# A change to a kernel

A Trainium2 kernel in raw Bass. Each change is traced through the code before it is run; then its result is given, and at the end why.

## The inputs

From the reference program:

~~~python
kernel_name = 'mk_xattn_ffn_d2_seqx_r4_cd0e2e'
~~~

The reference program's inputs, by name, type and shape:

~~~text
x: float32 [16, 256, 256]
itok_S_0_31: int32 [256]
ctx_1024: float32 [16, 256, 256]
mask_1x1xSxS2_fk1: float32 [1, 1, 256, 256]
L0_ffn_w_red: float32 [256, 16]
L0_ffn_wg: float32 [8, 16]
L0_ffn_W1: float32 [8, 256, 512]
L0_ffn_b1: float32 [8, 512]
L0_ffn_W2: float32 [8, 512, 256]
L0_ffn_b2: float32 [8, 256]
L1_xattn_Wq: float32 [256, 256]
L1_xattn_bq: float32 [256]
L1_xattn_Wk: float32 [256, 256]
L1_xattn_bk: float32 [256]
L1_xattn_Wv: float32 [256, 256]
L1_xattn_bv: float32 [256]
L1_xattn_Wo: float32 [256, 256]
L1_xattn_bo: float32 [256]
L1_ffn_gate_w: float32 [1024, 256]
L1_ffn_up_w: float32 [1024, 256]
L1_ffn_down_w: float32 [256, 1024]
L1_ffn_s_in: float32 [1]
L1_ffn_s_in_down: float32 [1]
~~~

## The kernel

This version passes the check below. Parts that the changes do not touch are left out, as marked.

~~~python
from contextlib import ExitStack
import numpy as np
import concourse.bass as bass
from concourse import mybir
ALU = mybir.AluOpType
ACT = mybir.ActivationFunctionType
AX = mybir.AxisListType
F32 = mybir.dt.float32
BF16 = mybir.dt.bfloat16
F16 = mybir.dt.float16
I32 = mybir.dt.int32
I16 = mybir.dt.int16
U32 = mybir.dt.uint32
P = 128
# ... lines 15 to 26 left out
class Steps:
    def __init__(self, eng, sem):
        self.eng, self.sem, self.n, self.i, self.per, self.start = eng, sem, 0, None, 0, 0
# ... lines 30 to 35 left out
    def put(self, ins):
        ins.then_inc(self.sem, 1)
        self.n += 1
        return self.n
    def need(self, n=None):
        n = self.n if n is None else n
        self.eng.wait_ge(self.sem, n if self.i is None else self.i * self.per + n)
# ... lines 43 to 45 left out
def two_layers_kernel(nc, x, itok, ctxT, ctxO, mask, w_redT, wgT, W1, b1, W2, b2,
                      WqT, bq, WkT, bk, WvT, bv, bvc, WoT, bo, gate_w, up_w, down_w, s_in, s_in_down, out):
    NT, D = x.shape
    NB, S = ctxT.shape[1], ctxT.shape[3]
    DC = D // P
    E1 = NB
# ... lines 52 to 56 left out
    JS = P // NB
    JU = JS // 2
    PU = P // 2
    NCH = -(-((S + E1 * (JU - 1)) // JU) // 2)
    NCH = -(-NCH // 2) * 2
    NG = -(-NCH // 4)
    NIX = 4 * NG + 8
# ... lines 64 to 81 left out
    XB = NB + 1
# ... lines 83 to 87 left out
    with es:
        def sb(name, shape, dt=F32, stack=es):
            return stack.enter_context(nc.sbuf_tensor(name, shape, dt))
        def sem(name):
            return es.enter_context(nc.semaphore(name))
        def sem2(name):
            return [sem(f"{name}{h}") for h in range(2)]
        bank = [es.enter_context(nc.psum_tensor(f"bank{i}", [P, 512], F32)) for i in range(2)]
# ... lines 96 to 98 left out
        ident = sb("ident", [P, P])
        identb = sb("identb", [P, P], BF16)
        ones = sb("ones", [P, P])
        before = sb("before", [P, P])
        iota_c = sb("iota_c", [P, P])
        iota_r = sb("iota_r", [P, 1])
        iota_ri = sb("iota_ri", [P, 1], I32)
        onesb = sb("onesb", [P, P], BF16)
        beforeb = sb("beforeb", [P, P], BF16)
        jslot = sb("jslot", [P, JS, NB])
# ... lines 109 to 114 left out
        CW = S + 2 * E2
# ... lines 116 to 126 left out
        maskS = sb("maskS", [P, 2, S])
# ... lines 128 to 130 left out
        boundc = sb("boundc", [P, 5])
        boundm = sb("boundm", [10, 1])
        mrow = sb("mrow", [P, 3, 2])
        flag = sb("flag", [1, 1], I32)
        ea = ExitStack()
        W1s = sb("W1s", [P, E2, DC, H2], F32, ea)
        W2s = sb("W2s", [P, E2, HC2, D], F32, ea)
        b1s = sb("b1s", [P, E2, H2], F32, ea)
        b2s = sb("b2s", [P, E2, D], F32, ea)
        itoki = sb("itoki", [P, 2], I32, ea)
        itf = sb("itf", [P, 2], F32, ea)
        neg = sb("neg", [P, 2], F32, ea)
        ohs = sb("ohs", [P, 2, E1], F32, ea)
        chki = sb("chki", [E1, 1], I32, ea)
        chkf = sb("chkf", [E1, 1], F32, ea)
        chkb = sb("chkb", [E1, P], F32, ea)
        cse = sb("cse", [P, 2, E1], F32, ea)
        posq = sb("posq", [P, 2, E1], F32, ea)
        pos1 = sb("pos1", [P, 2], F32, ea)
        pos1i = sb("pos1i", [P, 4], I32, ea)
        pos1f = sb("pos1f", [P, 4], F32, ea)
        sp1 = sb("sp1", [P, 2], F32, ea)
        lmat = sb("lmat", [P, 2, P], F32, ea)
        rmat = sb("rmat", [P, 2, NIX], F32, ea)
        pm16i = sb("pm16i", [P, 1], I32, ea)
        pmS = sb("pmS", [P, 1], F32, ea)
        valid = sb("valid", [P, NIX], F32, ea)
        inv = sb("inv", [P, NIX], F32, ea)
        idxf = sb("idxf", [P, NIX], F32, ea)
        idxu = sb("idxu", [P, NIX], U32, ea)
        nid1 = sb("nid1", [P, NIX], F32, ea)
        ecmp = W2s[0:1, E2 - 2:E2].rearrange("p e c d -> p (e c d)")[:, 0:2 * NIX * E1].rearrange("p (n e) -> p n e", e=E1)
        ecf = sb("ecf", [1, 2 * NIX], F32, ea)
        eci = sb("eci", [1, 2 * NIX], I32, ea)
        wredT_s = sb("wredT_s", [GR, D], F32, ea)
        wgT_s = sb("wgT_s", [GR, E2], F32, ea)
        wg2 = sb("wg2", [GR, E2], F32, ea)
        rnorm = sb("rnorm", [P, 2, E2], F32, ea)
        NXG = 4
        wmean = sb("wmean", [GR, 2], F32, ea)
        gwp = sb("gwp", [P, DC, 32], F32, ea)
        xg = [sb(f"xg{h}", [P, 4, D], F32, ea) for h in range(NXG)]
        bcmp = sb("bcmp", [1, 2, NSX, E2], F32, ea)
        row = [sb(f"row{h}", [P, 4, ROWW], F32, ea) for h in range(3)]
        xn0 = sb("xn0", [P, 4, D], F32, ea)
        xts = sb("xts", [P, 2, 4, DC, P], F32, ea)
        xt = xts[:, 0]
        bst = sb("bst", [P, 2, 4, 6], F32, ea)
        mv = sb("mv", [P, 3, 4, 2], F32, ea)
        rs = sb("rs", [P, 2, 4], F32, ea)
        nmr = sb("nmr", [P, 2, 4], F32, ea)
        lgt = sb("lgt", [P, 4, 2 * E2], F32, ea)
        ohb = sb("ohb", [P, 4, E2], BF16, ea)
        m8 = sb("m8", [P, 4, 8], F32, ea)
        i8 = sb("i8", [P, 4, 8], U32, ea)
        amf = sb("amf", [P, 4], F32, ea)
        oh = sb("oh", [P, 4, E2], F32, ea)
        cnt = sb("cnt", [P, E2], F32, ea)
        pq = sb("pq", [P, 4, E2], F32, ea)
        pf = sb("pf", [P, 4], F32, ea)
        pi = sb("pi", [P, 3, 4], U32, ea)
        zi = sb("zi", [1, E2], I32, ea)
        nck = sb("nck", [P, 4, E2], F32, ea)
        ncki = sb("ncki", [P, E2], I32, ea)
        bt = sb("bt", [1, 4, NSX], F32, ea)
        b_row = sb("b_row", [1, NSX], I32, ea)
        b_exp = sb("b_exp", [1, NSX], I32, ea)
        hid = sb("hid", [P, 4, H2], F32, ea)
        xz = [hid[:].rearrange("p u h -> p (u h)").rearrange("p (u z c t) -> p u z c t", u=4, z=2, c=DC),
              xts[:].rearrange("p k u c t -> p (k u c t)").rearrange("p (u z c t) -> p u z c t", u=4, z=2, c=DC)]
        ctxN = W1s[:].rearrange("p e c h -> p (e c h)").rearrange("p (e c d) -> p e c d", e=NB, c=DC)
        hidT = sb("hidT", [P, 2, HC2, P], F32, ea)
        gexT = hidT[:].rearrange("p k c t -> p k (c t)")
        lmx = sb("lmx", [P, 4], F32, ea)
        dl = sb("dl", [P, 4, E2], F32, ea)
        th = sb("th", [P, 4, E2], F32, ea)
        num = sb("num", [P, 4, E2], F32, ea)
        den = sb("den", [P, 4, E2], F32, ea)
# ... lines 209 to 214 stand in the diff
        X2 = sb("X2", [P, NXT, XW], F32, ec)
        st2 = sb("st2", [P, NXT, 6], F32, ec)
        mv2 = sb("mv2", [P, NXT, 2], F32, ec)
        sd2 = sb("sd2", [P, NXT], F32, ec)
        rs2 = sb("rs2", [P, NXT], F32, ec)
        nm2 = sb("nm2", [P, NXT], F32, ec)
        gmx = sb("gmx", [P, 12], F32, ec)
        gT = sb("gT", [P, DC, FF], BF16, ec)
        uT = sb("uT", [P, DC, FF], BF16, ec)
        dT = sb("dT", [P, FT, D], BF16, ec)
        ec2 = ExitStack()
        wq = sb("wq", [P, 3 * FT * D], BF16, ec2)
        wblk = sb("wblk", [P, 6, NWB], F32, ec2)
        wt = sb("wt", [P, 3 * FT * D // SLOTS], F32, ec2)
        wb1 = sb("wb1", [P, 3 * FT * D // SLOTS], F16, ec2)
        xn3 = sb("xn3", [P, 2, D], F32, ec2)
        xt3 = sb("xt3", [P, DC, S], F32, ec2)
        ctxo = sb("ctxo", [P, D], F32, ec2)
        ctxoT = sb("ctxoT", [P, DC, P], F32, ec2)
        fo = sb("fo", [P, 2, D], F32, ec2)
        ec2.close()
        NQ = 2 * FF
        hh = [sb(f"hh{h}", [P, NQ], F32, ec) for h in range(2)]
        hf = sb("hf", [P, 2 * NQ], F16, ec)
        hq = [sb(f"hq{h}", [P, NQ], BF16, ec) for h in range(2)]
        sb("room", [P, 384], F32, ec)
        wblkb = sb("wblkb", [P, NWB], BF16, ec)
        rsum = sb("rsum", [P, NH], F32, ec)
        xqT = sb("xqT", [P, 4, DC, P], BF16, ec)
        sb("gap", [P, 176], F32, ec)
        wraw = sb("wraw", [P, 3, FT * D], F32, ec)
# ... lines 246 to 248 left out
        cb = sb("cb", [P, DC, S], F32, eg)
        QT = sb("QT", [P, DC, S], F32, eg)
        KB = sb("KB", [P, DC, HG * S], F32, eg)
        V = sb("V", [P, 2, NH * VW], F32, eg)
        sm = sb("sm", [P, 2, 4, S], F32, eg)
# ... lines 254 to 259 left out
        nQT = [sb(f"nQT{h}", [P, DC, S], F32, en) for h in range(2)]
        nKB = [sb(f"nKB{h}", [P, DC, 2 * KW], F32, en) for h in range(2)]
        own2 = sb("own2", [P, 2], F32, en)
        nVB = [sb(f"nVB{h}", [P, NH // 2, 2 * VW], F32, en) for h in range(2)]
        nS = [sb(f"nS{h}", [P, NH, KW], F32, en) for h in range(2)]
        nM = [sb(f"nM{h}", [P, NH], F32, en) for h in range(2)]
        nC = [sb(f"nC{h}", [P, D], F32, en) for h in range(2)]
        nPT = [sb(f"nPT{h}", [P, 4, 2 * P], F32, en) for h in range(2)]
        en.close()
        sil = sb("sil", [P, 2, FF], F32, ec)
        hqT = sb("hqT", [P, 2, FT, P], BF16, ec)
        yo = sb("yo", [P, 2, 2, D], F32, ec)
        ec.close()
        row_parts = [slice(1, 3), slice(3, 9), slice(9, NTILE + 1)]
        done_parts = [slice(1, 9), slice(9, NTILE - 3), slice(NTILE - 3, NTILE + 1)]
        spare = ctxs[:].rearrange("p e c s -> p (e c s)")
        def carve(o, n, dt):
            return spare[:, o:o + n].bitcast(dt)
        NBX, NBH = 4 * D // BLOCK, 2 * NQ // BLOCK
        absx = [carve(0, 2 * D, BF16), carve(7424, 2 * D, BF16)]
        absh = carve(512, NQ, BF16)
        x4s = [x4[:].rearrange("p u d -> p (u d)"), spare[:, 6400:6400 + 4 * D]]
        xb = [carve(7936, 2 * D, BF16), carve(8448, 2 * D, BF16)]
        hb = wraw[:, 0, :].bitcast(BF16)
        halfx = [carve(4352, 256, BF16), carve(4608, 128, BF16), carve(4736, 64, BF16)]
        halfh = [carve(2560, 1024, BF16), carve(3584, 512, BF16), carve(4096, 256, BF16)]
        big, sc16 = carve(4800, 160, BF16), carve(4960, 160, F16)
        sc32, scb = carve(5120, 320, F32), carve(5440, 160, BF16)
        xf = carve(5600, 2 * D, F16)
        inv16 = carve(6112, 160, F16)
        def top(a):
            return a.bitcast(BF16).rearrange("p (n t) -> p n t", t=2)[:, :, 1]
        scored, turned = quad[:, :, 0:2 * P], quad[:, :, 2 * P:4 * P]
        s_const, s_itok, s_w, s_gatew, s_zero0 = sem("s_const"), sem("s_itok"), sem("s_w"), sem("s_gatew"), sem("s_zero0")
# ... lines 294 to 299 stand in the diff
        s_cen, s_gw, s_gwc, s_get, s_gex, s_eci, s_wm, s_wp = [
            sem(n) for n in ("s_cen", "s_gw", "s_gwc", "s_get", "s_gex", "s_eci", "s_wm", "s_wp")]
        s_mm, s_x1, s_oh, s_rk, s_pos = sem("s_mm"), sem("s_x1"), sem("s_oh"), sem("s_rk"), sem("s_pos")
        s_ziv, s_zd, s_btab = sem("s_ziv"), sem("s_zd"), sem("s_btab")
        s_ld, s_sc2 = [[sem(f"{n}{k}") for k in range(3)] for n in ("s_ld", "s_sc2")]
        s_dl, s_th, s_xb, s_tb, s_xtb = sem("s_dl"), sem("s_th"), sem("s_xb"), sem("s_tb"), sem("s_xtb")
        s_h1, s_hb, s_ge, s_ht, s_hte, s_o, s_ot, s_x2 = (sem("s_h1"), sem("s_hb"), sem("s_ge"), sem("s_ht"), sem("s_hte"),
                                                          sem("s_o"), sem("s_ot"), sem("s_x2"))
        s_bdone = sem("s_bdone")
        s_rsc, s_rb, s_rbt = sem("s_rsc"), sem("s_rb"), sem("s_rbt")
        s_idle = sem("s_idle")
        s_cw, s_kbz = sem("s_cw"), sem("s_kbz")
        s_cx = [sem(f"s_cx{k}") for k in range(3)]
        s_csd = sem("s_csd")
        s_cb, s_cxn, s_ct, s_cxt, s_ck, s_cke, s_cq, s_cqe, s_cv, s_cve = [
            sem(n) for n in ("s_cb", "s_cxn", "s_ct", "s_cxt", "s_ck", "s_cke", "s_cq", "s_cqe", "s_cv", "s_cve")]
        s_S, s_sub, s_exp, s_pT, s_pTe, s_pv, s_cn, s_cT, s_cTe, s_wo, s_fin = [
            sem(n) for n in ("s_S", "s_sub", "s_exp", "s_pT", "s_pTe", "s_pv", "s_cn", "s_cT", "s_cTe", "s_wo", "s_fin")]
        s_add = sem("s_add")
        s_cdone = sem("s_cdone")
        s_wr = sem("s_wr")
        s_ctx, s_bnd, s_bndT, s_flag, s_vg, s_vn = [sem(n) for n in ("s_ctx", "s_bnd", "s_bndT", "s_flag", "s_vg", "s_vn")]
        n_cb, n_xn, n_ct, n_xt, n_kv, n_kb, n_q, n_qe = [sem(n) for n in ("n_cb", "n_xn", "n_ct", "n_xt", "n_kv", "n_kb", "n_q", "n_qe")]
        n_kc, n_va, n_bo = s_cke, s_cve, s_wo
        n_S, n_add, n_fo, n_sub, n_exp, n_pT, n_pTe, n_pv = [sem(n) for n in ("n_S", "n_add", "n_fo", "n_sub", "n_exp", "n_pT", "n_pTe", "n_pv")]
        n_cn, n_cT, n_cTe, n_wo, n_fin = [sem(n) for n in ("n_cn", "n_cT", "n_cTe", "n_wo", "n_fin")]
        s_wl, s_wq, s_wT, s_wTe = [sem(n) for n in ("s_wl", "s_wq", "s_wT", "s_wTe")]
        s_dst, s_dsd, s_xq, s_xqT, s_xqe, s_gm, s_um, s_sil, s_hq, s_hT, s_hTe, s_dn, s_y = [
            sem(n) for n in ("s_dst", "s_dsd", "s_xq", "s_xqT", "s_xqe", "s_gm", "s_um", "s_sil", "s_hq", "s_hT", "s_hTe",
                             "s_dn", "s_y")]
        s_h, s_gs, s_nm2, s_x4 = sem("s_h"), sem("s_gs"), sem("s_nm2"), sem("s_x4")
        s_ax, s_ah = sem("s_ax"), sem("s_ah")
        s_out = sem2("s_out")
# ... lines 333 to 338 stand in the diff
            def load_expert(e):
                sp.dma_start(W1s[:, bass.ds(e, 1)], W1[:, bass.ds(e, 1)]).then_inc(s_w, 16)
                sp.dma_start(W2s[:, bass.ds(e, 1)], W2[:, bass.ds(e, 1)]).then_inc(s_w, 16)
            sp.dma_start(itoki[:], itok).then_inc(s_itok, 16)
            sp.dma_start(wredT_s[:], w_redT).then_inc(s_gatew, 16)
            sp.dma_start(wgT_s[:], wgT).then_inc(s_gatew, 16)
            for b0 in range(0, NB, 4):
                sp.dma_start(ctxN[:, b0:b0 + 4], ctxO[:, b0:b0 + 4]).then_inc(s_ctn[b0 // 8], 16)
            for b0 in range(0, NB, 4):
                sp.dma_start(ctxs[:, b0:b0 + 4, :, 0:S], ctxT[:, b0:b0 + 4]).then_inc(s_ctx, 16)
            sp.wait_ge(s_const, N_CONST)
            sp.dma_start(rows_d[E2 * R2:E2 * R2 + P, :], zeros[:, 0:ROWW]).then_inc(s_zero0, 16)
            for k in range(NXG):
                sp.wait_ge(s_gath[k], 64)
            sp.dma_start(b1s[:], b1.rearrange("e h -> (e h)").partition_broadcast(P).rearrange("p (e h) -> p e h", e=E2)).then_inc(s_w, 16)
            sp.dma_start(b2s[:], b2.rearrange("e h -> (e h)").partition_broadcast(P).rearrange("p (e h) -> p e h", e=E2)).then_inc(s_w, 16)
            sp.dma_start(WqS[:], WqT).then_inc(s_cw, 16)
            sp.dma_start(WkS[:], WkT).then_inc(s_cw, 16)
            sp.dma_start(WvS[:], WvT).then_inc(s_cw, 16)
            sp.dma_start(WoS[:], WoT).then_inc(s_cw, 16)
            sp.dma_start(bqS[:], bq).then_inc(s_cw, 16)
            sp.dma_start(bkS[:], bk).then_inc(s_cw, 16)
            sp.dma_start(bvS[:], bv.partition_broadcast(P)).then_inc(s_cw, 16)
# ... lines 362 to 370 stand in the diff
                r = sp.value_load(zi[0:1, e:e + 1], min_val=0, max_val=E2 * R2)
                sp.dma_start(rows_d[bass.ds(r, P), :], zeros[:, 0:ROWW]).then_inc(s_zd, 16)
            sp.wait_ge(s_zero0, 16)
            sp.wait_ge(s_btab, 1)
            first = [sp.value_load(b_row[0:1, u:u + 1], min_val=0, max_val=E2 * R2) for u in range(2)]
            for k in range(3):
                sp.wait_ge(s_scat[k], 16 * sum(count1(g) for g in range(k, NG, 3)))
            sp.wait_ge(s_zd, 16 * E2)
            for u in range(2):
                sp.dma_start(row[0][:, u, :], rows_d[bass.ds(first[u], P), :]).then_inc(s_ld[0], 16)
            def load_group(g, h):
                for u in range(4):
                    r = sp.value_load(b_row[0:1, bass.ds(g * 4 + u, 1)], min_val=0, max_val=E2 * R2)
                    sp.dma_start(row[h][:, u, :], rows_d[bass.ds(r, P), :]).then_inc(s_ld[h], 16)
            for h in range(1, 3):
                load_group(h, h)
            for n, w in enumerate((gate_w, up_w, down_w)):
                sp.dma_start(wraw[:, n, :], w.rearrange("p t d -> p (t d)")).then_inc(s_wr, 16)
            with sp.Fori(0, NTR - 1) as i:
                for h in range(3):
                    sp.wait_ge(s_sc2[h], i * 64 + 64)
                    load_group(i * 3 + (h + 3), h)
            sp.wait_ge(s_sc2[0], 64 * NTR)
            load_group(NG2 - 1, 0)
            for h in range(3):
                sp.wait_ge(s_ld[h], 64 * NTR + (0 if h else 64))
                sp.wait_ge(s_sc2[h], 64 * NTR + (0 if h else 64))
            sp.wait_ge(s_bdone, 3)
            for t, n, k in [(0, 2, 0), (2, 2, 1), (4, 4, 1)] + [(t, 4, 2) for t in range(8, NTILE, 4)]:
                if t == 2:
                    sp.wait_ge(s_cx[0], 16)
# ... lines 402 to 412 left out
        def _(pool):
            st = Steps(pool, s_p)
            pool.iota(iota_c[:], pattern=[[1, P]], base=0, channel_multiplier=0,
                      allow_small_or_imprecise_dtypes=True).then_inc(s_const, 1)
            st.link(pool.memset(ones[:], 1.0))
            pool.affine_select(out=before[:], in_=ones[:], compare_op=ALU.is_gt, fill=0.0, base=0,
                               pattern=[[1, P]], channel_multiplier=-1).then_inc(s_const, 1)
            pool.iota(jslot[:], pattern=[[1, JS], [0, NB]], base=0, channel_multiplier=0,
                      allow_small_or_imprecise_dtypes=True).then_inc(s_const, 1)
            pool.iota(sp1[:], pattern=[[P, 2]], base=1, channel_multiplier=1,
                      allow_small_or_imprecise_dtypes=True).then_inc(s_const, 1)
            pool.iota(iota_ri[:], pattern=[[0, 1]], base=0, channel_multiplier=1).then_inc(s_const, 1)
            st.link(pool.memset(ident[:], 0.0))
            pool.affine_select(out=ident[:], in_=ident[:], compare_op=ALU.not_equal, fill=1.0, base=0,
                               pattern=[[-1, P]], channel_multiplier=1).then_inc(s_const, 1)
            pool.memset(epsc[:], EPS)
            pool.memset(tscr[:], 1.0)
            pool.memset(gwp[:], 0.0).then_inc(s_const, 1)
            pool.memset(zeros[:], 0.0).then_inc(s_const, 1)
            pool.iota(iota_r[:], pattern=[[0, 1]], base=0, channel_multiplier=1,
                      allow_small_or_imprecise_dtypes=True).then_inc(s_const, 1)
            pool.iota(region[:], pattern=[[R2, E2]], base=0, channel_multiplier=0,
                      allow_small_or_imprecise_dtypes=True).then_inc(s_const, 1)
            pool.wait_ge(s_const, 10)
            pool.tensor_copy(identb[:], ident[:])
            pool.tensor_copy(onesb[:], ones[:])
            pool.tensor_copy(beforeb[:], before[:]).then_inc(s_const, 1)
            st.link(pool.affine_select(out=ownh[:], in_=ones[:, 0:HG], compare_op=ALU.is_ge, fill=0.0, base=0,
                                       pattern=[[-HD, HG]], channel_multiplier=1))
            st.link(pool.affine_select(out=ownh[:], in_=ownh[:], compare_op=ALU.is_ge, fill=0.0, base=HD - 1,
                                       pattern=[[HD, HG]], channel_multiplier=-1))
            pool.memset(hid[:], 0.0)
            pool.memset(xts[:], 0.0)
# ... lines 446 to 452 stand in the diff
                pool.wait_ge(s_pos, g + 1)
                pool.sem_inc(s_idle, 1)
                for u in range(count1(g)):
                    pool.indirect_dma_start(rows_d, bass.IndirectOffsetOnAxis(ap=pi[:, g % 3, u:u + 1], axis=0),
                                            row[g % 3][:, u, :], None, bounds_check=E2 * R2 - 1,
                                            oob_is_err=False).then_inc(s_scat[g % 3], 16)
            pool.wait_ge(s_tab, 1)
            for g in range(NXG):
                gather(g)
            for g in range(NG):
                if g:
                    scatter(g - 1)
                if g + NXG < NG:
                    pool.wait_ge(s_x1, 2 * g + 2)
                    gather(g + NXG)
            scatter(NG - 1)
            def rows_biased(g, h):
                pool.wait_ge(s_xb, g * 4 + 4)
                pool.wait_ge(s_rsc, g + 1)
                for u in range(4):
                    ex = pool.value_load(b_exp[0:1, bass.ds(g * 4 + u, 1)], min_val=0, max_val=E2 - 1)
                    if u == 0:
                        pool.sem_inc(s_idle, 1)
                    ins = pool.tensor_tensor(oT[:, u, :], b2s[:, bass.ds(ex, 1), :].rearrange("p o s -> p (o s)"),
                                             sco[:, 1 + h, u:u + 1].broadcast_to([P, D]), ALU.mult)
                ins.then_inc(s_rbt, 1)
                pool.wait_ge(s_rbt, g + 1)
                pool.sem_inc(s_idle, 1)
                pool.tensor_tensor(row[h][:, :, 0:D], oT, row[h][:, :, 0:D], ALU.add).then_inc(s_rb, 1)
            def rows_back(g, h, us=range(4)):
                for u in us:
# ... lines 484 to 499 left out
            narrow = pool.value_load(flag[0:1, 0:1], min_val=0, max_val=1)
# ... lines 501 to 518 left out
            with pool.If(narrow == 1):
                def context(b):
                    pool.tensor_copy(nCB[:], ctxs[:, bass.ds(b, 2), :, S - KW:S].rearrange("p b c s -> p c b s")).then_inc(n_cb, 1)
# ... lines 522 to 551 left out
                for b in range(NB - 4, NB + 1):
                    batch(b)
            with pool.Else():
                pool.sem_inc(s_cv, 1)
                with pool.Fori(0, NB) as b:
                    pool.wait_ge(s_cv, b + 1)
                    pool.tensor_copy(cb[:], ctxs[:, bass.ds(b, 1), :, 0:S].rearrange("p o c s -> p (o c) s")).then_inc(s_cb, 1)
                pool.wait_ge(s_cv, NB + 1)
# ... lines 560 to 563 left out
        def _(act):
# ... lines 565 to 569 left out
            for c in range(DC):
                ins = act.copy(ctxs[:, 0:NB, c, S:S + E2], gwp[:, c, 0:E2].unsqueeze(1).broadcast_to([P, NB, E2]))
# ... lines 572 to 575 left out
            def evacuate(g):
                for p in range(count1(g) // 2):
# ... lines 578 to 586 left out
            def normalised(g):
                act.wait_ge(s_nmr, g + 1)
                for u in range(count1(g)):
                    ins = act.activation(xn0[:, u, :], xg[g % NXG][:, u, :], ACT.Identity, bias=nmr[:, g % 2, u:u + 1],
# ... lines 591 to 598 left out
            for g in range(NG):
                if g + 1 < NG:
                    evacuate(g + 1)
                if g + 2 < NG:
# ... lines 603 to 606 left out
            for e in range(1, E2, 2):
                r = act.value_load(zi[0:1, e:e + 1], min_val=0, max_val=E2 * R2)
# ... lines 609 to 612 left out
            first = [act.value_load(b_row[0:1, u:u + 1], min_val=0, max_val=E2 * R2) for u in range(2, 4)]
            for k in range(3):
                act.wait_ge(s_scat[k], 16 * sum(count1(g) for g in range(k, NG, 3)))
# ... lines 616 to 683 left out
            narrow = act.value_load(flag[0:1, 0:1], min_val=0, max_val=1)
            with act.If(narrow == 1):
# ... lines 686 to 694 left out
                def queries_out(bt, h):
                    act.wait_ge(n_q, bt + 1)
                    for c in range(DC):
                        ins = act.activation(nQT[h][:, c, :], bank[6][:, c * S:(c + 1) * S], ACT.Identity,
# ... lines 699 to 726 left out
                def batch(b, h, first=False, k=None, p=None, rows=False, last=False, end=False):
# ... lines 728 to 741 left out
                    if not last and not end:
                        queries_out(b + 1, 1 - h)
                        if b is not NB - 2:
# ... lines 745 to 765 left out
                    if not last and not end and b is not NB - 2:
# ... lines 767 to 798 left out
                batch(NB - 3, 1)
                batch(NB - 2, 0)
                batch(NB - 1, 1, last=True)
                batch(NB, 0, end=True)
                done_roots(2)
            with act.Else():
                rows_roots(1)
                rows_roots(2)
                with act.Fori(0, NB) as b:
                    act.wait_ge(s_ct, b + 1)
                    act.copy(xt3[:].rearrange("p c s -> p (c s)"), bank[0][:]).then_inc(s_cxt, 1)
                    for c in range(DC):
                        act.wait_ge(s_cq, b * DC + (c + 1))
                        act.activation(QT[:, c, :], bank[1 + c % 2][:, 0:S], ACT.Identity, bias=bq4[:, c:c + 1],
# ... lines 813 to 823 left out
                act.wait_ge(s_fin, 2 * NB)
# ... lines 825 to 897 left out
                hidden_out(NGR - 1, u)
        @block.tensor
        def _(pe):
            pe.wait_ge(s_const, 2)
            pe.wait_ge(s_dv0, 1)
            pe.matmul(bank[0][:, 0:E1], before[:], ohs[:, 0, :], start=True, stop=True)
            pe.matmul(bank[0][:, E1:2 * E1], before[:], ohs[:, 1, :], start=True, stop=False)
            pe.matmul(bank[0][:, E1:2 * E1], ones[:], ohs[:, 0, :], start=False, stop=True)
            for c in range(2):
                ins = pe.matmul(bank[1][0:E1, 0:1], ohs[:, c, :], ones[:, 0:1], start=c == 0, stop=c == 1)
            ins.then_inc(s_pe0, 1)
            pe.wait_ge(s_cen, 1)
            pe.matmul(bank[7][:, 0:E2], ones[0:GR, :], wg2[:], start=True, stop=True).then_inc(s_pe0, 1)
            pe.wait_ge(s_dv0, 2)
            pe.matmul(bank[2][:, 0:E1], chkb[:], before[0:E1, 0:E1], start=True, stop=True)
            pe.matmul(bank[2][:, E1:2 * E1], chkb[:], before[0:E1, 0:E1], start=True, stop=False)
            pe.wait_ge(s_const, 6)
            pe.matmul(bank[2][:, E1:2 * E1], chkb[:], ident[0:E1, 0:E1], start=False, stop=True).then_inc(s_pe0, 1)
            for c in range(DC):
                ins = pe.matmul(bank[6][:, c * E2:(c + 1) * E2], wredT_s[:, c * P:(c + 1) * P], wgT_s[:], start=True, stop=True)
            ins.then_inc(s_pe0, 1)
            pe.wait_ge(s_dv0, 3)
            for c in range(2):
                ins = pe.matmul(bank[3][:, 0:NIX], lmat[:, c, :], rmat[:, c, :], start=c == 0, stop=c == 1)
            ins.then_inc(s_pe0, 1)
            pe.wait_ge(s_gw, 1)
            for b in range(2):
                pe.wait_ge(s_ctn[b], 32)
                for c in range(DC):
                    for j in range(4):
                        e = 8 * b + 2 * j
# ... lines 929 to 934 stand in the diff
                    ins = pe.transpose(bank[6 + b][:, n * P:(n + 1) * P], gexT[:, b, n * P:(n + 1) * P], ident[:])
                ins.then_inc(s_pe0, 1)
            pe.wait_ge(s_const, N_CONST)
            pe.wait_ge(s_eci, 1)
            pe.wait_ge(s_ctx, 16 * (NB // 4))
            pe.wait_ge(s_gwc, 1)
            pe.wait_ge(s_gex, 1)
            def turn(g):
                for p in range(count1(g) // 2):
                    pe.wait_ge(s_xn, g * 2 + (p + 1))
                    for u in range(2):
                        for c in range(DC):
                            ins = pe.transpose(bank[p][:, (u * DC + c) * P:(u * DC + c + 1) * P],
                                               xn0[:, 2 * p + u, c * P:(c + 1) * P], ident[:])
                    ins.then_inc(s_t, 1)
            def products(g, p):
                if g:
                    pe.wait_ge(s_x1, (g - 1) * 2 + (p + 1))
                for u in (2 * p, 2 * p + 1):
                    for z in range(2):
                        ex = pe.value_load(eci[0:1, (g * 4 + u) * 2 + z:(g * 4 + u) * 2 + z + 1], min_val=0, max_val=E1 - 1)
                        for c in range(DC):
                            ins = pe.matmul(quad[:, u, 0:CW], xz[g % 2][:, u, z, c, :],
                                            ctxs[:, bass.ds(ex, 1), c, :].rearrange("p o s -> p (o s)"),
                                            start=z + c == 0, stop=z + c == DC)
                ins.then_inc(s_mm, 1)
            def ranks(g):
                pe.wait_ge(s_oh, g + 1)
                for u in range(count1(g)):
                    for v in range(u + 1):
                        pe.matmul(bank[7][:, u * E2:(u + 1) * E2], (beforeb if v == u else onesb)[:], ohb[:, v, :],
                                  start=v == 0, stop=v == u)
                for v in range(count1(g)):
                    ins = pe.matmul(bank[7][:, 4 * E2:5 * E2], onesb[:], ohb[:, v, :], start=v == 0, stop=v == count1(g) - 1)
                ins.then_inc(s_rk, 1)
            turn(0)
            for g in range(NG):
                pe.wait_ge(s_xt, g * 2 + count1(g) // 2)
                products(g, 0)
                if g + 1 < NG:
                    turn(g + 1)
                if count1(g) > 2:
# ... lines 977 to 979 left out
            ranks(NG - 1)
            pe.wait_ge(s_w, 16 * (2 * E2 + 2))
            def rows_in(g):
                pe.wait_ge(s_xb, g * 4 + 4)
                for p in range(2):
                    for u in range(2):
                        for c in range(DC):
                            ins = pe.transpose(bank[p][:, (u * DC + c) * P:(u * DC + c + 1) * P],
                                               xn0[:, 2 * p + u, c * P:(c + 1) * P], ident[:])
                    ins.then_inc(s_tb, 1)
            def experts(g, last=False):
                def expert(u):
                    return pe.value_load(b_exp[0:1, bass.ds(g * 4 + u, 1)], min_val=0, max_val=E2 - 1)
# ... lines 993 to 1002 left out
                def turn_hidden(u):
                    pe.wait_ge(s_ge, g * 4 + (u + 1))
                    for c in range(HC2):
                        ins = pe.transpose(bank[4 + u % 2][:, c * P:(c + 1) * P], hid[:, u, c * P:(c + 1) * P], ident[:])
# ... lines 1007 to 1039 left out
            pe.transpose(bank[6][0:10, 0:P], bound[:], ident[:]).then_inc(s_bndT, 1)
            pe.wait_ge(s_bnd, 2)
            pe.transpose(bank[6][:, P:P + 10], boundm[:].broadcast_to([10, P]), ident[0:10, 0:10]).then_inc(s_bndT, 1)
            pe.wait_ge(s_flag, 1)
            narrow = pe.value_load(flag[0:1, 0:1], min_val=0, max_val=1)
# ... lines 1045 to 1056 left out
            with pe.If(narrow == 1):
                def rows_in(bt, first=False):
# ... lines 1059 to 1061 left out
                    for q in range(2):
                        for c in range(DC):
                            ins = pe.transpose(bank[6][:, c * S + q * P:c * S + (q + 1) * P], xn3[:, q, c * P:(c + 1) * P], ident[:])
# ... lines 1065 to 1077 left out
                def queries(bt):
                    pe.wait_ge(n_xt, bt + 1)
                    for n in range(DC):
                        for c in range(DC):
                            ins = pe.matmul(bank[6][:, n * S:(n + 1) * S], WqS[:, c, n * P:(n + 1) * P], xt3[:, c, :],
# ... lines 1083 to 1099 left out
                def probs_in(b, q, last=False):
                    pe.wait_ge(n_exp, b * 2 + (q + 1))
                    pe.wait_ge(n_add, b * 2 + (q + 1 if last else q + 2))
                    for c in range(DC):
                        for k in range(4):
                            ins = pe.transpose(turned[:, k, c * P:(c + 1) * P],
                                               nS[q][:, 4 * k + 2 * c:4 * k + 2 * c + 2, :].rearrange("p h s -> p (h s)"), ident[:])
# ... lines 1107 to 1121 left out
                def project_turn(b, q):
                    pe.wait_ge(n_cn, b * 2 + (q + 1))
                    pe.wait_ge(n_fo, b * 2 + (q + 1))
                    for k in range(DC):
                        ins = pe.transpose(bank[0][:, k * P:(k + 1) * P], nC[q][:, k * P:(k + 1) * P], ident[:])
# ... lines 1127 to 1132 left out
                def batch(b, h, first=False, p=None, last=False, end=False):
# ... lines 1134 to 1142 left out
                    if last:
                        pe.wait_ge(n_va, NB)
# ... lines 1145 to 1157 left out
                    if not last and not end and b is not NB - 2:
# ... lines 1159 to 1180 left out
                with pe.Fori(0, NB // 2 - 2) as i:
                    batch(i * 2 + 1, 1)
                    batch(i * 2 + 2, 0, p=i + 2)
                batch(NB - 3, 1)
                batch(NB - 2, 0)
                batch(NB - 1, 1, last=True)
                batch(NB, 0, end=True)
                pe.wait_ge(n_fin, 2 * NB)
            with pe.Else():
                with pe.Fori(0, NB) as b:
                    for q in range(2):
                        pe.wait_ge(s_cxn, b * 2 + (q + 1))
                        for c in range(DC):
                            ins = pe.transpose(bank[0][:, c * S + q * P:c * S + (q + 1) * P], xn3[:, q, c * P:(c + 1) * P], ident[:])
                    ins.then_inc(s_ct, 1)
                    pe.wait_ge(s_cb, b + 1)
                    for n in range(DC):
                        for c in range(DC):
                            ins = pe.matmul(bank[1 + n][:, 0:S], WkS[:, c, n * P:(n + 1) * P], cb[:, c, :],
# ... lines 1200 to 1207 left out
                    for n in range(DC):
                        pe.wait_ge(s_cke, b * DC + (n + 1))
                        for c in range(DC):
                            ins = pe.matmul(bank[1 + n][:, 0:S], WqS[:, c, n * P:(n + 1) * P], xt3[:, c, :],
# ... lines 1212 to 1226 left out
                    for j in range(2 * NC4):
# ... lines 1228 to 1231 left out
                        for m in range(4):
                            for k in range(2):
                                n = 2 * m + k
                                ins = pe.transpose(bank[5 + n // 4][:, (n % 4) * P:(n % 4 + 1) * P],
                                                   sm[:, j % 2, m, k * P:(k + 1) * P], ident[:])
# ... lines 1237 to 1246 left out
                        if c == NC4 - 1:
                            pe.wait_ge(s_cn, b * 2 + (q + 1))
                            for k in range(DC):
                                ins = pe.transpose(bank[0][:, k * P:(k + 1) * P], ctxo[:, k * P:(k + 1) * P], ident[:])
# ... lines 1251 to 1255 left out
                pe.wait_ge(s_fin, 2 * NB)
# ... lines 1257 to 1327 left out
        def _(v):
# ... lines 1329 to 1355 left out
            st.link(ts(pm16i[:], iota_ri[:], NB - 1, None, ALU.bitwise_and))
            st.link(v.tensor_copy(pmS[:], pm16i[:]))
            st.link(ts(pmS[:], pmS[:], float(S), -1.0, ALU.mult, ALU.add))
# ... lines 1359 to 1361 left out
                                           bank[0][:, 0:2 * E1].rearrange("p (c e) -> p c e", c=2), ALU.mult, ALU.add))
            st.link(tt(posq[:], posq[:], ohs[:], ALU.mult))
            st.link(red(pos1[:], posq[:], AX.X, ALU.add))
            st.link(v.tensor_copy(pos1i[:, 0:2], pos1[:]))
            st.link(ts(pos1i[:, 2:4], pos1i[:, 0:2], JS - 1, None, ALU.bitwise_and))
            st.link(ts(pos1i[:, 0:2], pos1i[:, 0:2], JS.bit_length() - 1, None, ALU.logical_shift_right))
            st.link(v.tensor_copy(pos1f[:], pos1i[:]))
            for c in range(2):
                ts(lmat[:, c, :], jslot[:].rearrange("p j b -> p (j b)"), pos1f[:, 2 + c:3 + c], sp1[:, c:c + 1],
                   ALU.is_equal, ALU.mult)
                ins = ts(rmat[:, c, :], iota_c[:, 0:NIX], pos1f[:, c:c + 1], None, ALU.is_equal)
            ins.then_inc(s_dv0, 1)
            v.wait_ge(s_sq0, 1)
            st.link(ts(rnorm[:, 0, :], rnorm[:, 0, :], 1e-4, None, ALU.max))
            st.link(v.reciprocal(rnorm[:, 1, :], rnorm[:, 0, :]))
            v.wait_ge(s_pe0, 4)
            v.wait_ge(s_const, 7)
            st.need()
            tt(gwp[:, :, 0:E2], bank[6][:, 0:DC * E2].rearrange("p (c e) -> p c e", c=DC), bm(rnorm[:, 1, :], DC),
               ALU.mult).then_inc(s_gw, 1)
            v.wait_ge(s_pe0, 5)
            st.link(ts(idxf[:], bank[3][:, 0:NIX], 1.0, pmS[:, 0:1], ALU.max, ALU.add))
            v.tensor_copy(idxu[:], idxf[:]).then_inc(s_tab, 1)
            st.link(tt(ecmp, bc(iota_c[0:1, 0:2 * NIX], E1), bm(cse[0:1, 1, :], 2 * NIX), ALU.is_ge))
            st.link(red(ecf[:], ecmp, AX.X, ALU.add))
            ts(eci[:], ecf[:], float(E1 - 1), None, ALU.min).then_inc(s_eci, 1)
            st.link(ts(valid[:], bank[3][:, 0:NIX], 0.0, None, ALU.is_gt))
            st.link(ts(inv[:], valid[:], -FAR, FAR, ALU.mult, ALU.add))
            ts(nid1[:], idxf[:], 1.0, None, ALU.add)
            v.wait_ge(s_const, 10)
# ... lines 1392 to 1397 stand in the diff
                    ins = v.tensor_copy(ctxs[:, 8 * b + q:8 * b + q + 7:2, :, S + E2:CW],
                                        bank[6 + b][:, 2 * q * P:(2 * q + 2) * P]
# ... lines 1400 to 1406 stand in the diff
                v.sem_inc(s_idle, 1)
                for u in range(count1(g)):
                    ins = v.bn_aggr(mv[:, g % 3, u, :], bst[:, 0, u, :])
                ins.then_inc(s_st[0], 1)
            def inverses(g):
                v.wait_ge(s_sd[0], g + 1)
                st.link(v.reciprocal(rs[:, g % 2, :], mv[:, g % 3, :, 1]))
                v.scalar_tensor_tensor(nmr[:, g % 2, :], mv[:, g % 3, :, 0], -1.0, rs[:, g % 2, :],
                                       ALU.mult, ALU.mult).then_inc(s_nmr, 1)
            def sums(g, p):
                R = row[g % 3]
                v.wait_ge(s_mm, g * 2 + (p + 1))
                tt(R[:, 2 * p:2 * p + 2, 0:D], xg[g % NXG][:, 2 * p:2 * p + 2, :], quad[:, 2 * p:2 * p + 2, 0:D], ALU.add)
                v.tensor_copy(lgt[:, 2 * p:2 * p + 2, :], quad[:, 2 * p:2 * p + 2, S:CW]).then_inc(s_x1, 1)
            def row_stats(g):
                R, m = row[g % 3], count1(g)
                v.wait_ge(s_x1, g * 2 + m // 2)
                for u in range(m):
                    ins = v.bn_stats(bst[:, 1, u, :], R[:, u, 0:D])
                st.link(ins)
                v.sem_inc(s_idle, 1)
                for u in range(m):
                    ins = v.bn_aggr(R[:, u, C_MR:C_MR + 2], bst[:, 1, u, :])
                ins.then_inc(s_st[1], 1)
                v.tensor_copy(R[:, 0:m, C_ID], nid1[:, 4 * g:4 * g + m])
                st.link(tt(lgt[:, 0:m, 0:E2], lgt[:, 0:m, 0:E2], bc(mv[:, g % 3, 0:m, 1], E2), ALU.mult))
                st.link(tt(lgt[:, 0:m, 0:E2], lgt[:, 0:m, 0:E2], lgt[:, 0:m, E2:2 * E2], ALU.add))
            def choice(g):
                R, m = row[g % 3], count1(g)
                v.wait_ge(s_sd[1], g + 1)
# ... lines 1437 to 1449 left out
            def places(g):
                m = count1(g)
# ... lines 1452 to 1461 left out
            for g in range(NG):
# ... lines 1463 to 1465 left out
                if g + 2 < NG:
                    stats1(g + 2)
                    inverses(g + 2)
                if count1(g) > 2:
                    sums(g, 1)
                if g == NG - 1:
                    places(g - 1)
                row_stats(g)
                if 0 < g < NG - 1:
                    places(g - 1)
                choice(g)
            places(NG - 1)
            v.wait_ge(s_pos, NG)
# ... lines 1479 to 1502 left out
            for n, a in enumerate((WqS[:], WkS[:])):
                red(bound[:, n:n + 1], a, AX.XY, ALU.max, apply_absolute_value=True)
            for n, a in enumerate((bqS[:], bkS[:])):
                red(bound[:, 3 + n:4 + n], a, AX.X, ALU.max, apply_absolute_value=True)
            red(bound[:, 5:6], maskS[:], AX.XY, ALU.max, apply_absolute_value=True)
            red(mrow[:, 0, :], maskS[:, :, 0:S - KW], AX.X, ALU.max)
            st.link(red(mrow[:, 1, :], maskS[:, :, S - KW:S], AX.X, ALU.max))
# ... lines 1510 to 1533 left out
            def context_size(k, n, to=None):
                red(boundc[:, bass.ds(k, 1)] if to is None else boundc[:, to:to + 1],
                    ctxs[:, bass.ds(k * n, n), :, 0:S].rearrange("p b c s -> p (b c) s"), AX.XY, ALU.max,
# ... lines 1537 to 1546 left out
            def experts(g, h, i, last=False):
                def expert(u):
                    return v.value_load(b_exp[0:1, bass.ds(g * 4 + u, 1)], min_val=0, max_val=E2 - 1)
# ... lines 1550 to 1619 left out
            narrow = v.value_load(flag[0:1, 0:1], min_val=0, max_val=1)
# ... lines 1621 to 1694 left out
            def weight_rounding(steps):
                steps.need()
                steps.link(ts(e8.bitcast(I32), amax.bitcast(I32), 0x7F800000, None, ALU.bitwise_and))
# ... lines 1698 to 1735 left out
            with v.If(narrow == 1):
# ... lines 1737 to 1741 left out
                def masked(b, q):
                    v.wait_ge(n_S, b * 2 + (q + 1))
                    tt(nS[q][:].rearrange("p (k m) s -> p k m s", k=4), scored.rearrange("p k (m s) -> p k m s", m=4),
                       maskS[:, q, S - KW:S].unsqueeze(1).unsqueeze(1).broadcast_to([P, 4, 4, KW]), ALU.add).then_inc(n_add, 1)
# ... lines 1746 to 1806 left out
                batch(NB - 2, 0, NB // 2 - 1)
                b = NB - 1
# ... lines 1809 to 1831 left out
            with v.Else():
# ... lines 1833 to 1835 left out
                with v.Fori(0, NB) as b:
# ... lines 1837 to 1839 left out
                    for n in range(DC):
                        v.wait_ge(s_ck, b * DC + (n + 1))
                        v.scalar_tensor_tensor(KB[:, n, :].rearrange("p (h s) -> p h s", h=HG), bm(bank[1 + n][:, 0:S], HG),
                                               bkS[:, n:n + 1], bc(ownh[:], S), ALU.add, ALU.mult).then_inc(s_cke, 1)
# ... lines 1844 to 1847 left out
                    for j in range(2 * NC4):
# ... lines 1849 to 1858 left out
                        tt(sm[:, j % 2], sm[:, j % 2], bc(nm[:, j % 2, :], S), ALU.subtract).then_inc(s_sub, 1)
# ... lines 1860 to 1868 left out
                    stg.leave(NB)
# ... lines 1870 to 1875 left out
                v.wait_ge(s_fin, 2 * NB)
# ... lines 1877 to 1957 left out
def kernel(x, itok_S_0_31, ctx_1024, mask_1x1xSxS2_fk1, L0_ffn_w_red, L0_ffn_wg, L0_ffn_W1, L0_ffn_b1, L0_ffn_W2,
# ... lines 1959 to 1964 left out
    B, S, D = x.shape
# ... lines 1966 to 1984 left out
    arrays = {
        "x": c(A(x).reshape(B * S, D)),
        "itok": c(A(itok_S_0_31).reshape(S // P, P).T),
        "ctxT": c(A(ctx_1024).transpose(2, 0, 1).reshape(D // P, P, B, S).transpose(1, 2, 0, 3)),
        "ctxO": c(A(ctx_1024).reshape(B, S // P, P, D).transpose(2, 0, 1, 3)),
        "mask": c(A(mask_1x1xSxS2_fk1).reshape(S // P, P, S).transpose(1, 0, 2)),
# ... lines 1991 to 2014 left out
    args.append(nc.dram_tensor("out", (B * S, D), F32, kind="ExternalOutput").ap())
    two_layers_kernel(nc, *args)
    r = run_bass_kernel_spmd(nc, [{f"in_{k}": a for k, a in arrays.items()}], core_ids=[0])
    out = np.empty((B * S, D), np.float32)
    out[:, feat] = r.results[0]["out"]
    return out.reshape(B, S, D)
~~~

## The check

Each version is built for the chip and then run in the instruction-level simulator with its race detector on. The run must end, and the outputs must be finite and agree with the reference within bounds. A version can fail by a data race, a semaphore race, a deadlock, NaN or inf, wrong values, a read of memory that it has not written, or a refusal by the build. The simulator fills memory that was never written with NaN and refuses most reads of bytes that still belong to an earlier tile. The race detector takes semaphore waits and drains, with what follows from them, as order. Queue order serves between TensorE's matmuls and transposes, except in the row-tile case below; on another engine it does not order a compute instruction's write after an earlier compute instruction's read, whatever the distance. It also counts as data races, when nothing orders them, two engines on one PSUM bank and 32-partition quadrant, reads included; two matmuls from different row tiles of one tiling mode into one bank and quadrant; and two Pool instructions in which different Q7 cores both read or both write the same 16 partitions, the cores being counted from each operand's start partition. A wait on an engine's compute instruction covers its earlier compute instructions. Most reads of SBUF or PSUM bytes last written under another tensor's name are refused, padding included.

## Change 1, to the kernel above

~~~diff
--- before.py
+++ after.py
@@ -209,6 +209,7 @@
         sco = sb("sco", [P, 4, 4], F32, ea)
         niF = sb("niF", [P, 2, 4], F32, ea)
         niU = sb("niU", [P, 3, 4], U32, ea)
+        slot = sb("slot", [1, JS * 2 * (NG - NXG)], I32, ea)
         oT = xts[:, 1].rearrange("p u c t -> p u (c t)")
         ea.close()
         ec = ExitStack()
@@ -294,6 +295,8 @@
         s_v, s_p = sem("s_v"), sem("s_p")
         s_pe0, s_dv0, s_sq0 = sem("s_pe0"), sem("s_dv0"), sem("s_sq0")
         s_tab, s_ctn = sem("s_tab"), sem2("s_ctn")
+        s_slt, s_slot = sem("s_slt"), sem("s_slot")
+        s_gsp = [sem(f"s_gsp{k}") for k in range(NXG)]
         s_gath, s_scat = [[sem(f"{n}{k}") for k in range(m)] for n, m in (("s_gath", NXG), ("s_scat", 3))]
         s_st, s_sd = sem2("s_st"), sem2("s_sd")
         s_nmr, s_xn, s_t, s_xt = sem("s_nmr"), sem("s_xn"), sem("s_t"), sem("s_xt")
@@ -333,6 +336,11 @@
         N_CONST = 12
         def count1(g):
             return min(4, NCH - 4 * g)
+        def by_pool(g):
+            return 2 if NXG <= g < NG else count1(g)
+        def by_sync(g):
+            return count1(g) - by_pool(g)
+        SYNC = [(g, u) for g in range(NG) for u in range(by_pool(g), count1(g))]
         block = es.enter_context(nc.Block())
         @block.sync
         def _(sp):
@@ -362,9 +370,21 @@
             sp.dma_start(boS[:], bo.partition_broadcast(P)).then_inc(s_cw, 16)
             sp.dma_start(bvcS[:], bvc).then_inc(s_cw, 16)
             sp.dma_start(maskS[:], mask).then_inc(s_cw, 16)
+            x3 = x.rearrange("(b s) d -> b s d", s=S)
+            def gather(g, u):
+                n = SYNC.index((g, u)) * JS
+                _, at = nc.values_load_multi_w_load_instructions(slot[0:1, n:n + JS], engines=[mybir.EngineType.SP],
+                                                                 min_val=0, max_val=S - 1)
+                for j in range(JS):
+                    sp.dma_start(xg[g % NXG][NB * j:NB * j + NB, u, :],
+                                 x3[:, bass.ds(at[j], 1), :].rearrange("b o d -> b (o d)")).then_inc(s_gsp[g % NXG], 16)
             sp.wait_ge(s_pe0, 7)
+            sp.wait_ge(s_slot, 1)
             for e in range(E2):
                 sp.wait_ge(s_x1, 2 * e + 2)
+                if e + NXG < NG:
+                    for u in range(by_pool(e + NXG), count1(e + NXG)):
+                        gather(e + NXG, u)
                 load_expert(e)
             sp.wait_ge(s_ziv, 1)
             for e in range(0, E2, 2):
@@ -446,7 +466,7 @@
             pool.memset(ctxs[:, NB:XB], 0.0).then_inc(s_const, 1)
             def gather(g):
                 pool.sem_inc(s_idle, 1)
-                for u in range(count1(g)):
+                for u in range(by_pool(g)):
                     pool.indirect_dma_start(xg[g % NXG][:, u, :], None, x,
                                             bass.IndirectOffsetOnAxis(ap=idxu[:, 4 * g + u:4 * g + u + 1], axis=0)).then_inc(s_gath[g % NXG], 16)
             def scatter(g):
@@ -929,6 +949,11 @@
                         ins = pe.matmul(bank[4 + b][32 * j:32 * j + 32, :], gwp[:, c, :], ctxN[:, e:e + 2, c, :],
                                         start=c == 0, stop=c == DC - 1)
                 ins.then_inc(s_pe0, 1)
+            pe.wait_ge(s_tab, 1)
+            for n, (g, u) in enumerate(SYNC):
+                ins = pe.matmul(bank[1][0:1, P + n * JS:P + (n + 1) * JS], idxf[:, 4 * g + u:4 * g + u + 1], ident[:, 0:P:NB],
+                                start=True, stop=True)
+            ins.then_inc(s_slt, 1)
             for b in range(2):
                 pe.wait_ge(s_get, b + 1)
                 for n in range(4):
@@ -1392,6 +1417,8 @@
             v.tensor_copy(cnt[:], region[:])
             for k in range(3):
                 st.link(v.memset(row[k][:, :, C_ID:ROWW], 0.0))
+            v.wait_ge(s_slt, 1)
+            v.tensor_copy(slot[:, 0:JS * len(SYNC)], bank[1][0:1, P:P + JS * len(SYNC)]).then_inc(s_slot, 1)
             for b in range(2):
                 v.wait_ge(s_pe0, b + 8)
                 for q in range(2):
@@ -1400,7 +1427,9 @@
                                         .rearrange("p (c j e) -> p j c e", c=DC, e=32)[..., 0:E2])
             ins.then_inc(s_gex, 1)
             def stats1(g):
-                v.wait_ge(s_gath[g % NXG], 64 * (g // NXG) + 16 * count1(g))
+                v.wait_ge(s_gath[g % NXG], 16 * sum(by_pool(k) for k in range(g % NXG, g + 1, NXG)))
+                if by_sync(g):
+                    v.wait_ge(s_gsp[g % NXG], 16 * JS * sum(by_sync(k) for k in range(g % NXG, g + 1, NXG)))
                 for u in range(count1(g)):
                     ins = v.bn_stats(bst[:, 0, u, :], xg[g % NXG][:, u, :])
                 st.link(ins)
~~~

### Trace

1. The hunks, in order.
   - New SBUF tensor `slot` [1, JS*2*(NG-NXG)] I32, last in `ea`.
   - New semaphores `s_slt`, `s_slot` and `s_gsp[0..3]`.
   - Helpers `by_pool`, `by_sync` and the list `SYNC`.
   - Sync: row loads from `x3` into `xg`, addressed by registers read from `slot`, placed in the expert-loading loop, plus a wait on `s_slot`.
   - Pool: `gather` now covers only `by_pool(g)` columns.
   - TensorE: after the `ctxN` products, waits `s_tab`, writes `bank[1][0:1, P:...]` and increments `s_slt`.
   - VectorE: waits `s_slt`, copies `bank[1]` to `slot` and increments `s_slot`.
   - VectorE `stats1`: new counts on `s_gath`, and a wait on `s_gsp`.

2. Sizes. `xt3` takes the whole of `bank[0]`, so DC*S = 512. `s_ctn[b0 // 8]` is waited to 32, two DMAs each, so NB = 16. DC = 2, S = 256, D = 256. `hid` viewed as (4, 2, 2, 128) gives H2 = 512, and `ctxN` filling `W1s` gives E2*2*512 = 16*512, so E2 = 8. JS = 8, JU = 4. NCH: (256+48)//4 = 76, halved 38, even 38. NG = 10, NIX = 48. `count1` is 4 for g 0..8 and 2 for g = 9.

3. `SYNC`. For g = 4..8, `by_pool` = 2 and u is 2 and 3, so 10 entries. For g = 9, `by_pool` = 2 = `count1`, so none. `slot` has 8*2*6 = 96 columns and 80 are used, all of them written by the copy. No read of `slot` goes past 80.

4. Are the indices right? `lmat` column m = j*16 + b, from `jslot` in (j b) order. `bank[3][m, n]` holds token+1 of slot j, and `idxf` = max(that, 1) + b*S - 1. For b = 0 this is the token s, or 0 when empty, within 0..255. `ident[:, 0:P:NB]` selects partitions 0, 16, ..., 112, so output j is `idxf[16j, 4g+u]`, which is at[j]. Sync loads `x3[:, at[j], :]`, rows b*256 + s, into partitions 16j..16j+15. That equals the indirect gather row for row. The products are an fp32 small integer times 1 plus zeros, with no NaN since all of `idxf` is written; the I32 conversion keeps the value.

5. TensorE operands: stationary [128,1], moving [128,8], output [1,8] at partition 0 in one bank, with both inputs in SBUF. Each matmul has start=True. It clears the bank's bits but not its data, as the Trainium skill's PSUM page says, and each is its own group in disjoint columns, so nothing is lost. `idxf` is written before the `idxu` copy that raises `s_tab`, and a linked step stands between. `ident` was covered by `wait_ge(s_const, 6)`.

6. Does `bank[1]` conflict? Before the change it held `bank[1][0:E1, 0:1]`; TensorE waits `s_dv0` 2 and later `s_tab`, both from VectorE past that read as far as printed lines show. The VectorE copy waits `s_slt`. The next TensorE write to `bank[1]` is `turn(0)`, which overwrites columns 128..207 as well. Could it pass the copy? TensorE waits `s_gex` 1 first, and VectorE raises `s_gex` on the `ctxs` copies, issued after the `slot` copy. A wait on a compute instruction covers that engine's earlier compute instructions, so `pe.wait_ge(s_gex, 1)` orders it. Between them TensorE writes only banks 6 and 7.

7. Circular wait at the start? TensorE needs `s_gw`, `s_ctn`, then `s_tab`. VectorE raises `s_gw` after `s_pe0` 4 and `s_tab` after `s_pe0` 5, both earlier on TensorE. VectorE then waits `s_slt`, which depends on none of its later work; its next wait, `s_pe0` b+8, lies behind the new matmuls. `s_pe0` counts are unchanged: 5, then 6 and 7 for `ctxN`, then 8 and 9. Sync waits 7 and `s_slot` 1, both reachable.

8. Sync's loop, by hand. e = 0: `s_x1` >= 2, loads group 4, u 2 and 3, 16 DMAs. e = 2: `s_x1` >= 6, group 6. e = 4: `s_x1` >= 10, group 8. e = 5: group 9, empty range. e = 6, 7: no gather. VectorE needs group 4 in `stats1(4)`, called at trip g = 2, after `sums(0, *)` and `sums(1, *)` gave `s_x1` 4. Group 8 is needed at trip 6, with `s_x1` already 12 against the 10 that Sync needs. No cycle.

9. Overwriting `xg[e % 4]`. Readers of group e are VectorE's `bn_stats` and `sums`, and ScalarE's `normalised`. `s_x1` 2e+2 follows both `sums` of group e. ScalarE's read leads by `s_xn` to the transposes, `s_xt`, the products, `s_mm`, then `sums`, so it is ordered too. Pool's group 0 writes to u = 2, 3 landed before `stats1(0)` passed 64. For group 4, Pool writes u = 0, 1 and Sync u = 2, 3: disjoint bytes. Sync's group 4 writes are covered by the `s_gsp` wait before VectorE's use, and so before group 8's.

10. Semaphore counts.
    - `s_gath`: g = 0: 64; g = 4: 16*(4+2) = 96; g = 8: 128; g = 9: 16*(4+2+2) = 128. Each matches what Pool raises.
    - `s_gsp`: g = 4: 16*8*2 = 256; g = 8: 512; g = 9 does not wait.
    
    The DMA page of the Trainium skill warns that two DMAs in flight on one semaphore can meet a partial count. Here each wait is for the full sum of everything issued so far, and group 8 issues only after group 4 was consumed. Sync's own `wait_ge(s_gath[k], 64)` sums exactly the first round, since later Pool gathers need `s_x1`.

11. `slot` space and aliasing. It adds 384 bytes at the end of `ea`, after which `ec` restarts from the same base; no earlier tensor moves. A tensor of `ec` such as `xqT` or `wraw` may share its bytes. `wraw` is loaded by Sync itself after the expert phase begins, and after waits on `s_scat` and `s_ld` that follow the register loads; compute writers of `ec` come later still, behind `s_w`, the last of whose DMAs Sync issues after reading `slot`. `slot` is dead by then. Total space cannot be formed from the printed lines, but growth is small.

12. Builder questions. Semaphores: about 150 named plus 6, against the 256 on the core, of which some are reserved. The multi-value load gives 8 SP registers at a time; TensorE already makes 76 unrolled `value_load` calls, so reuse of registers seems to be handled. Plain copies from Sync with a register offset on the DRAM side are as with `rows_d`. The destination rows are [16, 256] with partitions in dim 0. Whether the loader helper has a limit is not visible.

13. Weighing. No printed line yields a fault. The riskiest new access is VectorE's read of `bank[1]` columns 128..207 ahead of `turn(0)`, closed by `pe.wait_ge(s_gex, 1)`; next comes Sync's overwrite of `xg`, closed by `sp.wait_ge(s_x1, 2 * e + 2)`. The remaining doubt lies with the register load helper. The version is expected to pass.

Verdict before the run: it passes the check (chance of passing: 82 in 100).

### Result

The version passed the check. It also gave the right result on a Trainium2 chip.

## Why change 1 passed

A near version failed with a data race:

~~~text
RaceCondition: Single-core race (core 0)
WRITE(own2) without proper synchronization with prior op READ(row2) that updates s_sc22 to 192, but this WRITE only waited on s_sc22 >= 128. The prior op is SDMA packets on SWDGE queue 0 (qPoolDynamic) engines 0,1,2,3,4,5,6,7,8,9,10,11,12,13,14,15 (#101 on engine 0).
Prior Instruction I-2520 :  PL DMACopy out=[dt.float32@x_after_ffn_set:[[258, 4096], [1, 258]]] in=[dt.float32@row2_set+804:[[1072, 128], [1, 258]], dt.uint32@niU_set+11:[[12, 128], [1, 1]], R[Pool_val_4095_2518]] queue=qPoolDynamic mode=Copy oob_is_err=False cce_op=AluOpType.bypass single_packet=False ant_dge_precooked=False  update:S[s_sc22]+=16
[cut]
~~~

From that version to this one:

~~~diff
--- before.py
+++ after.py
@@ -163,5 +163,4 @@
         ecf = sb("ecf", [1, 2 * NIX], F32, ea)
         eci = sb("eci", [1, 2 * NIX], I32, ea)
-        slot = sb("slot", [1, 4 * JS * NIX // 4], I32, ea)
         wredT_s = sb("wredT_s", [GR, D], F32, ea)
         wgT_s = sb("wgT_s", [GR, E2], F32, ea)
@@ -211,4 +210,5 @@
         niF = sb("niF", [P, 2, 4], F32, ea)
         niU = sb("niU", [P, 3, 4], U32, ea)
+        slot = sb("slot", [1, JS * 2 * (NG - NXG)], I32, ea)
         oT = xts[:, 1].rearrange("p u c t -> p u (c t)")
         ea.close()
~~~

What decides the case is where `slot` sits in the allocation order. The tensors of `ea` are laid out in order. After `ea.close()` the `ec` tensors, and `own2` within them, reuse that space.

The near version put `slot` after `eci` with 4*8*48//4 = 384 words. Every later `ea` tensor, `row[2]` included, moved up 1536 bytes, while the `ec` tensors stayed. Its message reports a WRITE of `own2` against the DMA's READ of `row2`. That DMA raises `s_sc22` to 192, and the writer waited only for 128. Four DMAs of 16 make 64 per round, so 128 covers two rounds and 192 the third. The rule, from the message, is that the write needs a wait covering the last reader of its bytes.

Here `slot = sb("slot", [1, JS * 2 * (NG - NXG)], I32, ea)` stands after `niU`, the last `ea` tensor. It is 96 words and nothing moves, so `own2` keeps the neighbours of the passing kernel. They are likely the bytes of `xn0`, which follows `row`; the writer of `own2` and its waits are left out. Whether anything shares the new 384 bytes is not printed either. For e = 0 to 4 Sync reads `slot` before it issues `load_expert(e)`, and TensorE's wait on `s_w` follows all the expert loads.

The trace in hindsight. The forecast was right. Step 11 decided it with "no earlier tensor moves", which holds for every tensor of `ea`, since `slot` is last. It did not say that the near version's earlier place, with its 384 words, would shift `row` under `own2`, and step 13 ranked `bank[1]` and `xg` as riskier.

One clause of step 11 is false: it puts the load of `wraw` after waits on `s_scat` and `s_ld`, but Sync issues `sp.dma_start(wraw[:, n, :], ...)` before its first `sp.wait_ge(s_ld[h], ...)`. Only the `s_scat` waits come before it. The order it needs still holds, since Sync has read all its registers from `slot` in the expert loop, earlier in its own program. Recounted: NG = 10, 80 of 96 columns, `s_gath` 96 and 128, `s_gsp` 256 and 512, 76 `value_load` calls.

Step 11's sharers "such as xqT or wraw" are a guess, and its "compute writers" rest on left-out lines. Step 12's doubt about the register load is settled: it builds, and the run on the chip gave the right result. Step 11's open space total is settled too, because the kernel built.

To carry over. When a change adds a tensor to a stack whose space is reused after it closes, check which later tensors of that stack shift, and whether each new overlap has a wait or drain covering the old tensor's last accesses, DMA reads included. A tensor placed last leaves only its own bytes to check.
